# A change to a kernel

A Trainium2 kernel in Tile for eight cores. Each change is traced through the code before it is run; then its result is given, and at the end why.

## The inputs

From the reference program:

~~~python
kernel_name = 'mk_prb_d1_jaxref_r8_33c943'
~~~

The reference program's inputs, by name, type and shape, before any split over the cores:

~~~text
L0_attn_hidden_states: bfloat16 [16, 512, 128]
L0_attn_Wq: bfloat16 [128, 128]
L0_attn_bq: bfloat16 [128]
L0_attn_Wk: bfloat16 [32, 128]
L0_attn_bk: bfloat16 [32]
L0_attn_Wv: bfloat16 [32, 128]
L0_attn_bv: bfloat16 [32]
L0_attn_Wo: bfloat16 [128, 128]
L0_attn_bo: bfloat16 [128]
L0_ffn_w_gate: bfloat16 [352, 128]
L0_ffn_w_up: bfloat16 [352, 128]
L0_ffn_w_down: bfloat16 [128, 352]
~~~

## The kernel

This version passes the check below.

~~~python
import numpy as np
import ml_dtypes
import concourse.bass as bass
from concourse.libnrt import PhysicalAddress, get_dma_mask_from_physical, logical_to_physical_core_id
from concourse import mybir
DT = mybir.dt
F32, BF16, F16, U16, U32 = DT.float32, DT.bfloat16, DT.float16, DT.uint16, DT.uint32
A = mybir.AluOpType
AF = mybir.ActivationFunctionType
AX = mybir.AxisListType.X
SEQ, D, NB = 512, 128, 2
I, IB = 352, 22
EPS = 1e-5
SC = 1.0 / float(np.sqrt(8.0))
BETA = 2.0
DEN_LO = 1e-30
RAW_HI = 75.0 * float(np.sqrt(8.0))
ET = mybir.EngineType
def input_shard_spec():
    return {"L0_attn_hidden_states": (("core_a", "core_b", "hbm"), None, None)}
def _rope_table():
    inv = 1.0 / 10000.0 ** (np.arange(0, 8, 2, dtype=np.float32) / 8)
    pos = np.arange(SEQ, dtype=np.float32)
    ang = pos[:, None] * inv[None, :].astype(np.float32)
    s, c = np.sin(ang), np.cos(ang)
    t = np.concatenate([c, c, -s, s], -1).astype(np.float32)
    return np.ascontiguousarray(t.reshape(128, 4 * 16))
def kernel(tc, ins, outs):
    nc = tc.nc
    dve, act, pool, pe, sync = nc.vector, nc.scalar, nc.gpsimd, nc.tensor, nc.sync
    x_d = ins["L0_attn_hidden_states"]
    W = {k: ins["L0_attn_" + k] for k in ("Wq", "bq", "Wk", "bk", "Wv", "bv", "Wo", "bo")}
    wg_d, wu_d, wd_d = (ins["L0_ffn_w_" + k] for k in ("gate", "up", "down"))
    out_d = outs[0]
    ident_d = nc.inline_tensor(np.eye(128).astype(ml_dtypes.bfloat16), name="c_ident")
    rope_d = nc.inline_tensor(_rope_table(), name="c_rope")
    with (
        tc.tile_pool(name="const", bufs=1) as cp,
        tc.tile_pool(name="work", bufs=2) as wp,
        tc.tile_pool(name="psum", bufs=1, space=bass.MemoryType.PSUM) as pp,
    ):
        recv = cp.tile([128, 8, NB, 4, 128], BF16, name="recv")
        with tc.collective(replica_groups=[list(range(8))], shared_outs=[recv[:]], sems=3) as cc:
            if True:
                emit(tc, cc, cp, wp, pp, recv, nc, dve, act, pool, pe, sync, x_d, W, wg_d, wu_d, wd_d, out_d, ident_d, rope_d)
def emit(tc, cc, cp, wp, pp, recv, nc, dve, act, pool, pe, sync, x_d, W, wg_d, wu_d, wd_d, out_d, ident_d, rope_d):
    def side(shape, dt, name):
        return pp.tile(shape, dt, name=name, tag="side", bufs=2)
    def sring(name, shape=(128, 1024), dt=F32):
        return pp.tile(list(shape), dt, name=name, tag="S", bufs=2)
    ident = cp.tile([128, 128], BF16, name="ident")
    rope = cp.tile([128, 4, 16], F32, name="rope")
    xb = [cp.tile([128, 4, 128], BF16, name=f"xb{b}") for b in range(NB)]
    wq_sb = cp.tile([128, 128], BF16, name="wq_sb")
    wkv_sb = cp.tile([64, 128], BF16, name="wkv_sb")
    wo_sb = cp.tile([128, 128], BF16, name="wo_sb")
    b4 = cp.tile([4, 192], BF16, name="b4")
    bq4 = cp.tile([4, 128], BF16, name="bq4")
    bo1 = cp.tile([1, 128], BF16, name="bo1")
    wgu_sb = cp.tile([88, 8, 128], BF16, name="wgu_sb")
    wd_sb = cp.tile([128, I], BF16, name="wd_sb")
    def ld_x(b):
        sync.dma_start(out=xb[b][:], in_=x_d[b, :, :].rearrange("(p j) d -> p j d", j=4))
    def row4(v):
        return v[:].rearrange("(p n) -> p n", p=1).to_broadcast([4, v.shape[0]])
    warm = cp.tile([128, 1], F32, name="warm")
    dve.memset(warm[:], 0.0)
    act.activation(warm[:], warm[:], AF.Exp)
    ld_x(0)
    sync.dma_start(out=ident[:], in_=ident_d[:, :])
    sync.dma_start(out=wq_sb[:], in_=W["Wq"][:, :])
    sync.dma_start(out=wkv_sb[0:32, :], in_=W["Wk"][:, :])
    sync.dma_start(out=wkv_sb[32:64, :], in_=W["Wv"][:, :])
    sync.dma_start(out=rope[:], in_=rope_d[:, :].rearrange("p (j c) -> p j c", j=4))
    sync.dma_start(out=bq4[:], in_=row4(W["bq"]))
    sync.dma_start(out=b4[:, 128:160], in_=row4(W["bk"]))
    sync.dma_start(out=b4[:, 160:192], in_=row4(W["bv"]))
    sync.dma_start(out=wgu_sb[:, 0:4, :], in_=wg_d[:, :].rearrange("(c p) k -> p c k", p=88))
    sync.dma_start(out=wgu_sb[:, 4:8, :], in_=wu_d[:, :].rearrange("(c p) k -> p c k", p=88))
    ld_x(1)
    sync.dma_start(out=wd_sb[:], in_=wd_d[:, :])
    sync.dma_start(out=wo_sb[:], in_=W["Wo"][:, :])
    sync.dma_start(out=bo1[:], in_=W["bo"][:].rearrange("(p n) -> p n", p=1))
    mhalf = cp.tile([128, 4], F32, name="mhalf")
    cmat = cp.tile([128, 128], F32, name="cmat")
    ones = cp.tile([128, 128], BF16, name="ones")
    ones_f = cp.tile([128, 128], F32, name="ones_f")
    ident16 = cp.tile([128, 128], F16, name="ident16")
    ident4 = cp.tile([128, 128], F32, name="ident4")
    ones_pad = cp.tile([128, 56], BF16, name="ones_pad")
    q_pad = [cp.tile([128, 4, 16, 32], BF16, name=f"q_pad{b}") for b in range(NB)]
    k_pad = [cp.tile([128, 4, 4, 32], BF16, name=f"k_pad{b}") for b in range(NB)]
    vpad = [cp.tile([128, 4, 4, 56], BF16, name=f"vpad{b}") for b in range(NB)]
    def zero(eng, t, pat):
        eng.memset(t.rearrange(pat).bitcast(F32), 0.0)
    pool.memset(mhalf[:], -0.5)
    zero(dve, q_pad[0][:], "p j h d -> p (j h d)")
    dve.memset(cmat[:], BETA / (8.0 * SEQ))
    zero(pool, k_pad[0][:], "p j g d -> p (j g d)")
    zero(pool, vpad[0][:], "p j g d -> p (j g d)")
    pool.memset(k_pad[0][:, :, :, 8:9], 1.0)
    def late_consts():
        zero(pool, q_pad[1][:], "p j h d -> p (j h d)")
        zero(pool, k_pad[1][:], "p j g d -> p (j g d)")
        zero(pool, vpad[1][:], "p j g d -> p (j g d)")
        pool.memset(k_pad[1][:, :, :, 8:9], 1.0)
    wqkvT = cp.tile([128, 192], BF16, name="wqkvT")
    def centre(w, n, nm):
        acc = cp.tile([128, 1], F32, name=f"cacc_{nm}")
        junk = wp.tile([128, 128], BF16, name="cjunk")
        act.activation(junk[0:n, :], w[:], AF.Copy, scale=-1.0 / D, accum_out=acc[0:n, :])
        act.activation(w[:], w[:], AF.Identity, bias=acc[0:n, :])
    woT = cp.tile([128, 128], BF16, name="woT")
    def prep_wo():
        ps = side([128, 128], BF16, "wops")
        pe.transpose(ps[:], wo_sb[:], ident[:])
        dve.tensor_copy(woT[:], ps[:])
    brow4 = cp.tile([4, 4, 192], BF16, name="brow4")
    def prep_bias():
        act.copy(
            b4[:, 0:128].rearrange("p (h g d) -> p g h d", g=4, h=4), bq4[:].rearrange("p (g h d) -> p g h d", g=4, h=4)
        )
        for j in range(4):
            act.activation(brow4[:, j, :], b4[:], AF.Copy, scale=ident4[0:4, j : j + 1])
    wguT = cp.tile([128, 2, 352], F16, name="wguT")
    wdT = cp.tile([128, 3, 128], BF16, name="wdT")
    def grid_v(a, shape, nm):
        v = wp.tile(shape, F32, name=f"v_{nm}", tag="wv", bufs=3)
        dve.tensor_scalar(v[:].bitcast(U32), a.bitcast(U32), 0x7F800000, 0x00400000, A.bitwise_and, A.bitwise_or)
        dve.tensor_scalar(v[:], v[:], 1.5, float(2**22), A.max, A.mult)
        return v
    def grid_q(a, v):
        pool.tensor_tensor(a, a, v[:], A.add)
        pool.tensor_tensor(a, a, v[:], A.subtract)
    def wscale(src, shape_b, nm, mulfin):
        bm = wp.tile(shape_b, F32, name=f"bm_{nm}", tag="wbm")
        dve.tensor_reduce(bm[:], src, AX, A.max, apply_absolute_value=True)
        s = wp.tile(shape_b, F32, name=f"s_{nm}", tag="wsc")
        dve.tensor_scalar(s[:], bm[:], 1.0 / 6.0, 1e-12, A.mult, A.max)
        r = wp.tile(shape_b, F32, name=f"r_{nm}", tag="wr")
        dve.reciprocal(r[:], s[:])
        dve.tensor_scalar(r[:], r[:], 1.0 - 2.0**-21, None, A.mult)
        if mulfin != 1.0:
            dve.tensor_scalar(s[:], s[:], mulfin, None, A.mult)
        return s, r
    wq16, wst = {}, {}
    def w_scale(w):
        if w == "d":
            src, n, nb = wd_sb[:].rearrange("p (b i) -> p b i", i=16), 128, IB
        else:
            src, n, nb = wgu_sb[:, 4 * w : 4 * w + 4, :].rearrange("p c (b i) -> p (c b) i", i=16), 88, 32
        s, r = wscale(src, [n, nb], f"w{w}", 0.5 if w == "d" else 1.0)
        a = wp.tile([n, nb, 16], F32, name="wa", tag="wa", bufs=3)
        pool.tensor_tensor(a[:], src, r[:].unsqueeze(2).to_broadcast([n, nb, 16]), A.mult)
        wst[w] = (a, s, n, nb)
    def w_v(w):
        a, s, n, nb = wst[w]
        v = grid_v(a[:], [n, nb, 16], f"w{w}")
        grid_q(a[:], v)
        if w == "d":
            wq = wp.tile([128, 352], BF16, name="wdq", tag="wdq")
            o = wq[:].rearrange("p (i b) -> p b i", b=IB)
        else:
            wq = wp.tile([88, 4, 128], F16, name="wq16", tag="wq16")
            o = wq[:].rearrange("p c (b i) -> p (c b) i", i=16)
        pool.tensor_tensor(o, a[:], s[:].unsqueeze(2).to_broadcast([n, nb, 16]), A.mult)
        wq16[w] = wq
    def w_tr(w):
        ps = side([128, 352], F16, "wgps")
        for c in range(4):
            pe.transpose(ps[:, 88 * c : 88 * c + 88], wq16[w][:, c, :], ident16[0:88, 0:88])
        dve.tensor_copy(wguT[:, w, :].rearrange("p (i b) -> p i b", b=IB), ps[:].rearrange("p (b i) -> p i b", i=16))
    def wd_tr():
        ps = side([128, 3, 128], BF16, "wdps")
        for c, n in enumerate((128, 128, 96)):
            pe.transpose(ps[0:n, c, :], wq16["d"][:, 128 * c : 128 * c + n], ident[:])
        dve.tensor_copy(wdT[:, 0:2, :], ps[:, 0:2, :])
        dve.tensor_copy(wdT[0:96, 2, :], ps[0:96, 2, :])
    st = [dict() for _ in range(NB)]
    def front(b, fast):
        S = st[b]
        xps = side([128, 512], BF16, "xps")
        for j in range(4):
            pe.transpose(xps[:, 128 * j : 128 * j + 128], xb[b][:, j, :], ident[:])
        stats = wp.tile([128, 4, 6], F32, name="stats")
        mv = cp.tile([128, 4, 2], F32, name=f"mv{b}")
        for j in range(4):
            dve.bn_stats(stats[:, j, :], xb[b][:, j, :])
        for j in range(4):
            dve.bn_aggr(mv[:, j, :], stats[:, j, :])
        ve = wp.tile([128, 4], F32, name="ve")
        dve.tensor_scalar(ve[:], mv[:, :, 1], EPS, None, A.add)
        rstd = cp.tile([128, 4], F32, name=f"rstd{b}")
        pool.tensor_tensor(rstd[:], ve[:], mhalf[:], A.pow)
        sd = wp.tile([128, 4], BF16, name="sd")
        pool.tensor_tensor(sd[:], ve[:], rstd[:], A.mult)
        rp = wp.tile([128, 4, 16], F32, name="rp")
        pool.tensor_tensor(rp[:], rope[:], rstd[:].unsqueeze(2).to_broadcast([128, 4, 16]), A.mult)
        S.update(mv=mv, rstd=rstd)
        if fast:
            dve.tensor_copy(ident4[:], ident[:])
            centre(wq_sb, 128, "q")
        xT = wp.tile([128, 512], BF16, name="xT")
        (act.copy if fast else dve.tensor_copy)(xT[:], xps[:])
        if fast:
            centre(wkv_sb, 64, "kv")
            ps = side([128, 192], BF16, "wps")
            pe.transpose(ps[:, 0:128], wq_sb[:], ident[:])
            pe.transpose(ps[:, 128:192], wkv_sb[:], ident[0:64, 0:64])
            act.copy(
                wqkvT[:, 0:128].rearrange("p (h g d) -> p g h d", g=4, h=4),
                ps[:, 0:128].rearrange("p (g h d) -> p g h d", g=4, h=4),
            )
            act.copy(wqkvT[:, 128:192], ps[:, 128:192])
            prep_bias()
            xcentre(b)
            xq_a(b)
            pool.tensor_copy(ident16[:], ident[:])
            late_consts()
        yield
        yield
        yield
        yield
        sps = side([4, 128], BF16, "sps4")
        pe.transpose(sps[:], sd[:], ident[:])
        sdT = wp.tile([4, 128], BF16, name="sdT")
        (act.copy if fast else dve.tensor_copy)(sdT[:], sps[:])
        yield
        yield
        if fast:
            t = sring("qkvps", (128, 4, 256))
            parts = [(t, 0, 4)]
        else:
            parts = [(None, 0, 2), (None, 2, 2)]
        t1 = wp.tile([128, 4, 20, 8], BF16, name="t1")
        t2 = wp.tile([128, 4, 20, 8], BF16, name="t2")
        for t, j0, nj in parts:
            if t is None:
                t = side([128, 2, 256], F32, "qkvps1")
            for j in range(nj):
                pe.matmul(
                    t[:, j, 0:192], xT[:, 128 * (j0 + j) : 128 * (j0 + j) + 128], wqkvT[:], start=(j % 2 == 0),
                    stop=False, skip_group_check=True,
                )
            for j in range(nj):
                pe.matmul(
                    t[:, j, 0:192], sdT[:], brow4[:, j0 + j, :], start=False, stop=(j % 2 == 1), skip_group_check=True
                )
            js = slice(j0, j0 + nj)
            qk = t[:, :, 0:160].rearrange("p j (h d) -> p j h d", d=8)
            for lo, hi in ((16, 20), (0, 16)) if fast else ((0, 20),):
                n = hi - lo
                dve.tensor_tensor(
                    t1[:, js, lo:hi, :], qk[:, :, lo:hi, :], rp[:, js, 0:8].unsqueeze(2).to_broadcast([128, nj, n, 8]),
                    A.mult,
                )
                for o in range(2):
                    dve.tensor_tensor(
                        t2[:, js, lo:hi, 4 * o : 4 * o + 4], qk[:, :, lo:hi, 1 - o :: 2],
                        rp[:, js, 8 + 4 * o : 12 + 4 * o].unsqueeze(2).to_broadcast([128, nj, n, 4]), A.mult,
                    )
                if fast and lo:
                    k_add(b, t1, t2, dve)
            if fast:
                for j in range(4):
                    act.activation(
                        vpad[b][:, j, :, 24:32], t[:, j, 160:192].rearrange("p (g d) -> p g d", d=8), AF.Copy,
                        scale=rstd[:, j : j + 1],
                    )
            else:
                dve.tensor_tensor(
                    vpad[b][:, js, :, 24:32], t[:, :, 160:192].rearrange("p j (g d) -> p j g d", d=8),
                    rstd[:, js].unsqueeze(2).unsqueeze(2).to_broadcast([128, nj, 4, 8]), A.mult,
                )
            yield
            yield
            yield
        if not fast:
            k_add(b, t1, t2, dve)
        dve.tensor_tensor(q_pad[b][:, :, :, 0:8], t1[:, :, 0:16, :], t2[:, :, 0:16, :], A.add)
        yield
        yield
        yield
        ss = wp.tile([128, 4, 20], F32, name="ss")
        kps = side([128, 4], F32, "kps")
        kr = wp.tile([128, 4], F32, name="kr")
        dve.tensor_reduce(ss[:, :, 16:20], k_pad[b][:, :, :, 0:8], AX, A.add, apply_absolute_value=True)
        for j in range(4):
            pe.matmul(kps[:], cmat[:], ss[:, j, 16:20], start=(j == 0), stop=(j == 3))
        kT = cp.tile([128, 512], BF16, name=f"kT{b}")
        qT = cp.tile([128, 4, 512], BF16, name=f"qT{b}")
        kq = side([128, 512], BF16, "kTps")
        for j in range(4):
            pe.transpose(kq[:, 128 * j : 128 * j + 128], k_pad[b][:, j, :, :], ident[:])
        (act.copy if fast else dve.tensor_copy)(kT[:], kq[:])
        dve.tensor_reduce(ss[:, :, 0:16], q_pad[b][:, :, :, 0:8], AX, A.add, apply_absolute_value=True)
        dve.tensor_scalar(kr[:], kps[:], -1.0, None, A.mult)
        dve.tensor_tensor(
            q_pad[b][:, :, :, 8].rearrange("p j (h g) -> p j h g", g=4),
            ss[:, :, 0:16].rearrange("p j (h g) -> p j h g", g=4),
            kr[:].unsqueeze(1).unsqueeze(1).to_broadcast([128, 4, 4, 4]),
            A.mult,
        )
        S.update(kT=kT, qT=qT)
        yield
        yield
        yield
        for h in range(4):
            q_tr(b, h, act.copy if fast and h % 2 else dve.tensor_copy)
            yield
            yield
    def k_add(b, t1, t2, eng):
        eng.tensor_tensor(k_pad[b][:, :, :, 0:8], t1[:, :, 16:20, :], t2[:, :, 16:20, :], A.add)
    def q_tr(b, h, cpy):
        qT = st[b]["qT"]
        ps = side([128, 512], BF16, "qTps")
        for j in range(4):
            pe.transpose(
                ps[:, 128 * j : 128 * j + 128], q_pad[b][:, j, 4 * h : 4 * h + 4, :], ident[:]
            )
        cpy(qT[:, h, :], ps[:])
    def mk_units(b):
        u = [(0, (h,), 0, 512) for h in range(4)]
        if b == 0:
            return u + [(j, (h,), 0, 512) for j in range(1, 4) for h in range(4)]
        for lo in (0, 256):
            u += [(j, (2 * hp, 2 * hp + 1), lo, 256) for j in range(1, 4) for hp in range(2)]
        return u
    units = [mk_units(b) for b in range(NB)]
    NSPEC = 7
    def s_mm(b, n, g, o):
        S = st[b]
        j, hs, lo, w = units[b][n]
        r = S["qT"][32 * g : 32 * g + 32, hs[0] : hs[0] + len(hs), lo : lo + w]
        pe.matmul(
            o, S["kT"][32 * g : 32 * g + 32, 128 * j : 128 * j + 128], r, start=True, stop=True, tile_position=(32 * g, 0)
        )
    def pv(b, n, g, P):
        j, hs, lo, w = units[b][n]
        half, gg = g // 2, g % 2
        bank = st[b]["XY"][half]
        nq, dq = (gg, 2 + gg) if half == 0 else (2 + gg, gg)
        last = n == len(units[b]) - 1
        for i, h in enumerate(hs):
            o = 24 - 8 * h
            for pos, wgt in ((nq, vpad[b][:, j, g, o : o + 32]), (dq, ones_pad[:, o : o + 32])):
                pe.matmul(
                    bank[32 * pos : 32 * pos + 32, lo : lo + w], wgt, P[:, i * w : i * w + w], start=(n == 0), stop=last,
                    skip_group_check=True, tile_position=(0, 32 * pos),
                )
    halves = [(b, n, half) for b in range(NB) for n in range(len(units[b])) for half in range(2)]
    def attention():
        pend = []
        def flush(k):
            for _ in range(min(k, len(pend))):
                b, n, half, P = pend.pop(0)
                if n == 0 and half == 0:
                    st[b]["XY"] = [pp.tile([128, 512], F32, name=f"{nm}{b}", tag=nm) for nm in "XY"]
                for gg in range(2):
                    pv(b, n, 2 * half + gg, P[:, 512 * gg : 512 * gg + 512])
        def s_half(k):
            b, n, half = halves[k]
            t = sring("sps")
            for gg in range(2):
                s_mm(b, n, 2 * half + gg, t[:, 512 * gg : 512 * gg + 512])
            return t
        cur = s_half(0)
        for k, (b, n, half) in enumerate(halves):
            P = wp.tile([128, 1024], BF16, name="P", tag="P", bufs=10)
            act.activation(P[:], cur[:], AF.Exp, scale=SC)
            pend.append((b, n, half, P))
            nxt = s_half(k + 1) if k + 1 < len(halves) else None
            while pend[0][0] != b:
                flush(1)
            late = b == 1 and n < 3
            if late:
                if len(pend) > 6:
                    flush(1)
            else:
                flush(max(0, min(2, len(pend) - 1)))
            cur = nxt
            if n == NSPEC - 1 and half == 1:
                flush(len(pend))
                repair(b, k + 1, cur)
            yield k
        flush(len(pend))
        yield len(halves)
    def check_high(b):
        S = st[b]
        sq = wp.tile([128, 4, 20, 8], BF16, name="sq")
        pool.tensor_tensor(sq[:, :, 16:20, :], k_pad[b][:, :, :, 0:8], k_pad[b][:, :, :, 0:8], A.mult)
        pool.tensor_tensor(sq[:, :, 0:16, :], q_pad[b][:, :, :, 0:8], q_pad[b][:, :, :, 0:8], A.mult)
        yield
        s2 = wp.tile([128, 4, 20], F32, name="s2")
        dve.tensor_reduce(s2[:], sq[:], AX, A.add)
        km = wp.tile([128, 4], F32, name="km")
        dve.tensor_reduce(km[:], s2[:, :, 16:20].rearrange("p j g -> p g j"), AX, A.max)
        yield
        ps = side([128, 128], F32, "kmps")
        pe.transpose(ps[0:4, :], km[:], ident4[:])
        kx = wp.tile([4, 4], F32, name="kx")
        dve.tensor_reduce(kx[:, 0:1], ps[0:4, :], AX, A.max)
        dve.tensor_scalar(kx[:], ident4[0:4, 0:4], kx[:, 0:1], None, A.mult)
        yield
        ps2 = side([128, 4], F32, "kmps2")
        pe.matmul(ps2[:], ones_f[0:4, :], kx[:], start=True, stop=True)
        k2 = wp.tile([128, 4], F32, name="k2")
        dve.tensor_scalar(k2[:], ps2[:], 1.02, None, A.mult)
        u2 = wp.tile([128, 4, 16], F32, name="u2")
        dve.tensor_tensor(
            u2[:].rearrange("p j (h g) -> p j h g", g=4),
            s2[:, :, 0:16].rearrange("p j (h g) -> p j h g", g=4),
            k2[:].unsqueeze(1).unsqueeze(1).to_broadcast([128, 4, 4, 4]),
            A.mult,
        )
        c2 = wp.tile([128, 4, 16], F32, name="c2")
        dve.tensor_scalar(c2[:], q_pad[b][:, :, :, 8], -1.0, RAW_HI, A.mult, A.add)
        dve.tensor_tensor(c2[:], c2[:], c2[:], A.mult)
        dve.tensor_tensor(u2[:], u2[:], c2[:], A.is_gt)
        fl = cp.tile([128, 2], F32, name=f"fl{b}")
        dve.tensor_reduce(fl[:, 0:1], u2[:].rearrange("p j h -> p (j h)"), AX, A.max)
        S["fl"] = fl
        yield
    def check_low(b):
        S = st[b]
        mn = wp.tile([128, 1], F32, name="mn")
        dve.tensor_reduce(mn[64:128, :], S["XY"][0][64:128, :], AX, A.min)
        dve.tensor_reduce(mn[0:64, :], S["XY"][1][0:64, :], AX, A.min)
        dve.tensor_scalar(S["fl"][:, 1:2], mn[:], DEN_LO, None, A.is_lt)
    def check_flag(b):
        S = st[b]
        ps = side([1, 2], F32, "flps")
        pe.matmul(ps[:], ones_f[:, 0:1], S["fl"][:], start=True, stop=True)
        m = wp.tile([1, 1], F32, name="flm")
        dve.tensor_reduce(m[:], ps[:], AX, A.max)
        fi = cp.tile([1, 1], DT.int32, name=f"fi{b}")
        dve.tensor_scalar(fi[:], m[:], 1.0, None, A.min)
        S["fi"] = fi
    def repair(b, k, cur):
        S = st[b]
        r = nc.values_load(S["fi"][0:1, 0:1], engines=(ET.PE, ET.Activation, ET.DVE), min_val=0, max_val=1)
        with tc.If(r != 0):
            mx = wp.tile([128, 4, 16], F32, name="mx", bufs=1)
            for j in range(4):
                for h in range(4):
                    for g in range(4):
                        ps = side([128, 512], F32, "mxps")
                        pe.matmul(
                            ps[:], S["qT"][32 * g : 32 * g + 8, h, 128 * j : 128 * j + 128],
                            S["kT"][32 * g : 32 * g + 8, :], start=True, stop=True, tile_position=(32 * g, 0),
                        )
                        dve.tensor_reduce(mx[:, j, 4 * h + g : 4 * h + g + 1], ps[:], AX, A.max)
            dve.tensor_scalar(q_pad[b][:, :, :, 8], mx[:], -1.0, None, A.mult)
            for h in range(4):
                q_tr(b, h, dve.tensor_copy)
            for n in range(NSPEC):
                for g in range(4):
                    ps = side([128, 512], F32, "redo")
                    s_mm(b, n, g, ps[:])
                    P = wp.tile([128, 512], BF16, name="Pr")
                    act.activation(P[:], ps[:], AF.Exp, scale=SC)
                    pv(b, n, g, P[:])
            bb, n, half = halves[k]
            for gg in range(2):
                s_mm(bb, n, 2 * half + gg, cur[:, 512 * gg : 512 * gg + 512])
    def evacuate(b, lo, w):
        S = st[b]
        X, Y = S["XY"]
        sl = slice(lo, lo + w)
        den = wp.tile([128, w], F32, name="den", tag=f"den{w}")
        num = wp.tile([128, w], F32, name="num", tag=f"num{w}")
        dve.tensor_copy(den[0:64, :], X[64:128, sl])
        dve.tensor_copy(num[0:64, :], X[0:64, sl])
        dve.tensor_copy(den[64:128, :], Y[0:64, sl])
        dve.tensor_copy(num[64:128, :], Y[64:128, sl])
        return den, num
    def ctx(b, lo, w, dn, eng):
        S = st[b]
        den, num = dn
        cT = wp.tile([128, w], BF16, name="cT", tag=f"cT{w}")
        for o in range(0, w, 128):
            dve.reciprocal(den[:, o : o + 128], den[:, o : o + 128])
            eng.tensor_tensor(cT[:, o : o + 128], num[:, o : o + 128], den[:, o : o + 128], A.mult)
        S[f"cT{lo}"] = cT
    def grid16(a, shape, nm):
        v = wp.tile(shape, F16, name=f"v16_{nm}", tag=f"v16_{nm}")
        dve.tensor_scalar(v[:].bitcast(U16), a.bitcast(U16), 0x7C00, 0x0200, A.bitwise_and, A.bitwise_or)
        dve.tensor_scalar(v[:], v[:], 1.5, 512.0, A.max, A.mult)
        t = wp.tile(shape, F16, name=f"t16_{nm}", tag=f"t16_{nm}")
        dve.tensor_tensor(t[:], a, v[:], A.add)
        dve.tensor_tensor(t[:], t[:], v[:], A.subtract)
        return t
    def xcentre(b):
        S = st[b]
        xc = wp.tile([128, 4, 128], F32, name="xc")
        for j in range(4):
            dve.tensor_scalar(xc[:, j, :], xb[b][:, j, :], S["mv"][:, j, 0:1], None, A.subtract)
        x4 = xc[:].rearrange("p j (b i) -> p j b i", i=16)
        bm = wp.tile([128, 4, 8], F32, name="xbm")
        dve.tensor_reduce(bm[:], x4, AX, A.max, apply_absolute_value=True)
        S.update(x4=x4, bm=bm)
    def xq_a(b):
        S = st[b]
        rstd, x4, bm = S["rstd"], S["x4"], S["bm"]
        rb = rstd[:].unsqueeze(2).to_broadcast([128, 4, 8])
        s = wp.tile([128, 4, 8], F32, name="xs")
        pool.tensor_tensor(s[:], bm[:], rb, A.mult)
        dve.tensor_scalar(s[:], s[:], 1.0 / 6.0, 1e-12, A.mult, A.max)
        r = wp.tile([128, 4, 8], F32, name="xr")
        dve.reciprocal(r[:], s[:])
        pool.tensor_tensor(r[:], r[:], rb, A.mult)
        a = wp.tile([128, 4, 8, 16], F32, name="xa")
        pool.tensor_tensor(a[:], x4, r[:].unsqueeze(3).to_broadcast([128, 4, 8, 16]), A.mult)
        S.update(xa=a, xs=s)
    def xq_v(b):
        S = st[b]
        a, s = S["xa"], S["xs"]
        v = grid_v(a[:], [128, 4, 8, 16], "x")
        grid_q(a[:], v)
        xq = wp.tile([128, 4, 8, 16], F16, name="xq")
        pool.tensor_tensor(xq[:], a[:], s[:].unsqueeze(3).to_broadcast([128, 4, 8, 16]), A.mult)
        S["xq"] = xq
    def xq_tr(b):
        S = st[b]
        ps = side([128, 512], F16, "xqps")
        for j in range(4):
            pe.transpose(ps[:, 128 * j : 128 * j + 128], S["xq"][:, j, :, :].rearrange("p b i -> p (b i)"), ident16[:])
        xqT = wp.tile([128, 512], F16, name="xqT")
        dve.tensor_copy(xqT[:], ps[:])
        S["xqT"] = xqT
    def gate_up(b, j):
        S = st[b]
        if j == 0:
            S["h2"] = wp.tile([128, 4, 352], F32, name="h2")
        gp, up = (side([128, 352], F32, nm) for nm in ("gps", "ups"))
        for w, t in ((0, gp), (1, up)):
            pe.matmul(t[:], S["xqT"][:, 128 * j : 128 * j + 128], wguT[:, w, :], start=True, stop=True)
        th = wp.tile([128, 352], F32, name="th")
        act.activation(th[:], gp[:], AF.Tanh, scale=0.5)
        dve.scalar_tensor_tensor(th[:], th[:], 1.0, gp[:], A.add, A.mult)
        dve.tensor_tensor(S["h2"][:, j, :], th[:], up[:], A.mult)
    def h_scale(b, j0, nj):
        S = st[b]
        h2 = S["h2"][:, j0 : j0 + nj, :]
        if j0 == 0:
            S["hq"] = wp.tile([128, 4, 352], BF16, name="hq")
        bm = wp.tile([128, nj, IB], F32, name="hbm")
        dve.tensor_reduce(bm[:], h2.rearrange("p j (i b) -> p j b i", b=IB), AX, A.max, apply_absolute_value=True)
        s = wp.tile([128, nj, IB], F32, name="hs")
        dve.tensor_scalar(s[:], bm[:], 1.0 / 6.0, 2e-12, A.mult, A.max)
        r = wp.tile([128, nj, IB], F32, name="hr")
        dve.reciprocal(r[:], s[:])
        a = wp.tile([128, nj, 352], F16, name="ha")
        pool.tensor_tensor(
            a[:].rearrange("p j (i b) -> p j i b", b=IB),
            h2.rearrange("p j (i b) -> p j i b", b=IB),
            r[:].unsqueeze(2).to_broadcast([128, nj, 16, IB]),
            A.mult,
        )
        sb = wp.tile([128, nj, IB], BF16, name="hsb")
        dve.tensor_copy(sb[:], s[:])
        S[f"ha{j0}"] = (a, sb)
    def h_v(b, j0, nj):
        S = st[b]
        a, sb = S[f"ha{j0}"]
        q = grid16(a[:], [128, nj, 352], "h")
        pool.tensor_tensor(
            S["hq"][:, j0 : j0 + nj, :].rearrange("p j (i b) -> p j i b", b=IB),
            q[:].rearrange("p j (i b) -> p j i b", b=IB),
            sb[:].unsqueeze(2).to_broadcast([128, nj, 16, IB]),
            A.mult,
        )
    def hq_tr(b, c):
        S = st[b]
        if c == 0:
            S["hqT"] = wp.tile([128, 3, 512], BF16, name="hqT")
        n = (128, 128, 96)[c]
        ps = side([128, 512], BF16, "hqps")
        for j in range(4):
            pe.transpose(ps[0:n, 128 * j : 128 * j + 128], S["hq"][:, j, 128 * c : 128 * c + n], ident[:])
        dve.tensor_copy(S["hqT"][0:n, c, :], ps[0:n, :])
    out_sb = [cp.tile([128, 4, 128], BF16, name=f"out_sb{b}") for b in range(NB)]
    def final_base(b, js):
        S = st[b]
        ps = side([128, 4, 128], F32, "fps")
        for j in js:
            mm = lambda l, r, s=False: pe.matmul(ps[:, j, :], l, r, start=s, stop=False, skip_group_check=True)
            mm(ident[:], xb[b][:, j, :], j == js[0])
            mm(ones[0:1, :], bo1[:])
            for c, n in enumerate((128, 128, 96)):
                mm(S["hqT"][0:n, c, 128 * j : 128 * j + 128], wdT[0:n, c, :])
        return ps
    def final_wo(b, js, ps, cpy):
        cT = st[b][f"cT{128 * js[0]}"]
        for i, j in enumerate(js):
            pe.matmul(
                ps[:, j, :], cT[:, 128 * i : 128 * i + 128], woT[:], start=False, stop=(j == js[-1]), skip_group_check=True
            )
        cpy(out_sb[b][:, js[0] : js[-1] + 1, :], ps[:, js[0] : js[-1] + 1, :])
    def send(b, js, sem):
        jl, jh = js[0], js[-1] + 1
        for arm in tc.SwitchCoreId([ET.Pool], n=256):
            rank = arm.logical % 8
            dst = logical_to_physical_core_id(arm.logical - rank, arm.node_id_4)
            to = PhysicalAddress.from_phys(dst, node_id=arm.node_id_4)
            mask = get_dma_mask_from_physical(arm.pa.phys, dst)
            cc.remote_dma(
                recv[:, rank, b, jl:jh, :], out_sb[b][:, jl:jh, :], remote_sem=cc.sems[sem], pid=to.pnc,
                routing_id=to.rid, dma_engine_mask=mask,
            )
            if rank == 0:
                total = 0
                for r in range(8):
                    src = logical_to_physical_core_id(arm.logical + r, arm.node_id_4)
                    total += bin(get_dma_mask_from_physical(src, dst)).count("1")
                cc.wait_inc(cc.sems[sem], total, acquire=[recv[:, :, b, jl:jh, :]])
    pid = sync.partition_id()
    def store(b, js):
        jl, jh = js[0], js[-1] + 1
        dst = out_d[:, :, :].rearrange("(r b) (p j) d -> b p r j d", b=NB, j=4)[b]
        with tc.If(pid == 0):
            for r in (0, 4):
                sync.dma_start(
                    out=dst[:, r : r + 4, jl:jh, :].rearrange("p r j d -> p r (j d)"),
                    in_=recv[:, r : r + 4, b, jl:jh, :].rearrange("p r j d -> p r (j d)"),
                )
    def chain_ffn():
        xq_v(0)
        w_scale(0)
        yield 1
        w_scale(1)
        yield 4
        w_v(0)
        xq_tr(0)
        yield 2
        w_v(1)
        yield 5
        w_tr(0)
        yield 5
        w_tr(1)
        yield 1
        for j in range(4):
            gate_up(0, j)
            yield 2
            if j == 1:
                h_scale(0, 0, 2)
        h_v(0, 0, 2)
        h_scale(0, 2, 2)
        yield 1
        xcentre(1)
        yield 2
        h_v(0, 2, 2)
        xq_a(1)
        yield 3
        xq_v(1)
        w_scale("d")
        for c in range(3):
            yield 1
            hq_tr(0, c)
        yield 1
        w_v("d")
        xq_tr(1)
        yield 2
        for j in range(4):
            gate_up(1, j)
            yield 2
            if j == 1:
                h_scale(1, 0, 2)
                wd_tr()
        h_v(1, 0, 2)
        h_scale(1, 2, 2)
        yield 3
        h_v(1, 2, 2)
    def chain_b():
        yield
        yield from check_high(0)
        yield from front(1, False)
        prep_wo()
        yield
        yield from check_high(1)
    def steps(gen):
        for v in gen:
            for _ in range(v or 1):
                yield
    with tc.manual_schedule():
        for _ in front(0, True):
            pass
    tc.no_sync_barrier()
    dve.memset(ones_f[:], 1.0)
    dve.memset(ones[:], 1.0)
    dve.memset(ones_pad[:], 0.0)
    dve.memset(ones_pad[:, 24:32], 1.0)
    with tc.manual_schedule(engines={ET.PE, ET.Activation}):
        chains = [steps(chain_b()), steps(chain_ffn())]
        A_js, B_js = [0, 1], [2, 3]
        dn = {}
        for k in attention():
            if k in (9, 41):
                check_low(k // 32)
            if k in (11, 43):
                check_flag(k // 32)
            if k == 33:
                dn[0] = evacuate(0, 0, 512)
            if k == 36:
                ctx(0, 0, 512, dn[0], pool)
            if k == 46:
                fin0 = final_base(0, range(4))
            if k == 47:
                final_wo(0, range(4), fin0, dve.tensor_copy)
                send(0, range(4), 0)
                store(0, range(4))
            if k == 54:
                dn[1] = evacuate(1, 0, 256)
                ctx(1, 0, 256, dn[1], dve)
            if k == 53:
                for c in range(3):
                    hq_tr(1, c)
            if k == 57:
                finA = final_base(1, A_js)
            if k == 59:
                final_wo(1, A_js, finA, dve.tensor_copy)
                send(1, A_js, 1)
                store(1, A_js)
            if k == 61:
                finB = final_base(1, B_js)
            for c in chains:
                next(c, None)
        for c in chains:
            for _ in c:
                pass
        dn[2] = evacuate(1, 256, 256)
        ctx(1, 256, 256, dn[2], dve)
        final_wo(1, B_js, finB, act.copy)
        send(1, B_js, 2)
        store(1, B_js)
~~~

## The check

Each version is built for the chip and then run in the instruction-level simulator with its race detector on. The run must end, and the outputs must be finite and agree with the reference within bounds. A version can fail by a data race, a semaphore race, a deadlock, NaN or inf, wrong values, a read of memory that it has not written, or a refusal by the build. The simulator fills memory that was never written with NaN and refuses most reads of bytes that still belong to an earlier tile. Tile gives a tile its slot at its first write; tiles of one tag take their slots in the order in which the code first writes them, while other ready work may be reordered; a deadlock over slots is found when the kernel is built. The race detector takes semaphore waits and drains, with what follows from them, as order. Queue order serves between TensorE's matmuls and transposes, except in the row-tile case below; on another engine it does not order a compute instruction's write after an earlier compute instruction's read, whatever the distance. It also counts as data races, when nothing orders them, two engines on one PSUM bank and 32-partition quadrant, reads included; two matmuls from different row tiles of one tiling mode into one bank and quadrant; and two Pool instructions in which different Q7 cores both read or both write the same 16 partitions, the cores being counted from each operand's start partition. A wait on an engine's compute instruction covers its earlier compute instructions. Most reads of SBUF or PSUM bytes last written under another tensor's name are refused, padding included.

## Change 1, to the kernel above

~~~diff
--- before.py
+++ after.py
@@ -89,21 +89,23 @@
     ident4 = cp.tile([128, 128], F32, name="ident4")
     ones_pad = cp.tile([128, 56], BF16, name="ones_pad")
     q_pad = [cp.tile([128, 4, 16, 32], BF16, name=f"q_pad{b}") for b in range(NB)]
-    k_pad = [cp.tile([128, 4, 4, 32], BF16, name=f"k_pad{b}") for b in range(NB)]
+    k_pad = [cp.tile([128, 4, 2, 4, 32], BF16, name=f"k_pad{b}") for b in range(NB)]
     vpad = [cp.tile([128, 4, 4, 56], BF16, name=f"vpad{b}") for b in range(NB)]
     def zero(eng, t, pat):
         eng.memset(t.rearrange(pat).bitcast(F32), 0.0)
     pool.memset(mhalf[:], -0.5)
     zero(dve, q_pad[0][:], "p j h d -> p (j h d)")
     dve.memset(cmat[:], BETA / (8.0 * SEQ))
-    zero(pool, k_pad[0][:], "p j g d -> p (j g d)")
+    zero(pool, k_pad[0][:], "p j r g d -> p (j r g d)")
     zero(pool, vpad[0][:], "p j g d -> p (j g d)")
-    pool.memset(k_pad[0][:, :, :, 8:9], 1.0)
+    for r in range(2):
+        pool.memset(k_pad[0][:, :, r, r::2, 8:9], 1.0)
     def late_consts():
         zero(pool, q_pad[1][:], "p j h d -> p (j h d)")
-        zero(pool, k_pad[1][:], "p j g d -> p (j g d)")
+        zero(pool, k_pad[1][:], "p j r g d -> p (j r g d)")
         zero(pool, vpad[1][:], "p j g d -> p (j g d)")
-        pool.memset(k_pad[1][:, :, :, 8:9], 1.0)
+        for r in range(2):
+            pool.memset(k_pad[1][:, :, r, r::2, 8:9], 1.0)
     wqkvT = cp.tile([128, 192], BF16, name="wqkvT")
     def centre(w, n, nm):
         acc = cp.tile([128, 1], F32, name=f"cacc_{nm}")
@@ -113,7 +115,11 @@
     woT = cp.tile([128, 128], BF16, name="woT")
     def prep_wo():
         ps = side([128, 128], BF16, "wops")
-        pe.transpose(ps[:], wo_sb[:], ident[:])
+        wop = wp.tile([128, 128], BF16, name="wop")
+        dve.tensor_copy(
+            wop[:].rearrange("p (r a c) -> p a r c", r=2, a=2), wo_sb[:].rearrange("p (a r c) -> p a r c", r=2, a=2)
+        )
+        pe.transpose(ps[:], wop[:], ident[:])
         dve.tensor_copy(woT[:], ps[:])
     brow4 = cp.tile([4, 4, 192], BF16, name="brow4")
     def prep_bias():
@@ -284,15 +290,20 @@
         ss = wp.tile([128, 4, 20], F32, name="ss")
         kps = side([128, 4], F32, "kps")
         kr = wp.tile([128, 4], F32, name="kr")
-        dve.tensor_reduce(ss[:, :, 16:20], k_pad[b][:, :, :, 0:8], AX, A.add, apply_absolute_value=True)
+        for r in range(2):
+            dve.tensor_reduce(
+                ss[:, :, 16 + r : 20 : 2], k_pad[b][:, :, r, r::2, 0:8], AX, A.add, apply_absolute_value=True
+            )
         for j in range(4):
             pe.matmul(kps[:], cmat[:], ss[:, j, 16:20], start=(j == 0), stop=(j == 3))
-        kT = cp.tile([128, 512], BF16, name=f"kT{b}")
+        kT = cp.tile([128, 2, 512], BF16, name=f"kT{b}")
         qT = cp.tile([128, 4, 512], BF16, name=f"qT{b}")
-        kq = side([128, 512], BF16, "kTps")
-        for j in range(4):
-            pe.transpose(kq[:, 128 * j : 128 * j + 128], k_pad[b][:, j, :, :], ident[:])
-        (act.copy if fast else dve.tensor_copy)(kT[:], kq[:])
+        for r in range(2):
+            kq = side([128, 512], BF16, "kTps")
+            for j in range(4):
+                pe.transpose(kq[:, 128 * j : 128 * j + 128], k_pad[b][:, j, r, :, :], ident[:])
+            (act.copy if fast else dve.tensor_copy)(kT[:, r, :], kq[:])
+            yield
         dve.tensor_reduce(ss[:, :, 0:16], q_pad[b][:, :, :, 0:8], AX, A.add, apply_absolute_value=True)
         dve.tensor_scalar(kr[:], kps[:], -1.0, None, A.mult)
         dve.tensor_tensor(
@@ -310,7 +321,10 @@
             yield
             yield
     def k_add(b, t1, t2, eng):
-        eng.tensor_tensor(k_pad[b][:, :, :, 0:8], t1[:, :, 16:20, :], t2[:, :, 16:20, :], A.add)
+        for r in range(2):
+            eng.tensor_tensor(
+                k_pad[b][:, :, r, r::2, 0:8], t1[:, :, 16 + r : 20 : 2, :], t2[:, :, 16 + r : 20 : 2, :], A.add
+            )
     def q_tr(b, h, cpy):
         qT = st[b]["qT"]
         ps = side([128, 512], BF16, "qTps")
@@ -331,13 +345,14 @@
     def s_mm(b, n, g, o):
         S = st[b]
         j, hs, lo, w = units[b][n]
-        r = S["qT"][32 * g : 32 * g + 32, hs[0] : hs[0] + len(hs), lo : lo + w]
+        p0 = 64 * (g // 2)
+        r = S["qT"][p0 : p0 + 64, hs[0] : hs[0] + len(hs), lo : lo + w]
         pe.matmul(
-            o, S["kT"][32 * g : 32 * g + 32, 128 * j : 128 * j + 128], r, start=True, stop=True, tile_position=(32 * g, 0)
+            o, S["kT"][p0 : p0 + 64, g % 2, 128 * j : 128 * j + 128], r, start=True, stop=True, tile_position=(p0, 0)
         )
     def pv(b, n, g, P):
         j, hs, lo, w = units[b][n]
-        half, gg = g // 2, g % 2
+        half, gg = g % 2, g // 2
         bank = st[b]["XY"][half]
         nq, dq = (gg, 2 + gg) if half == 0 else (2 + gg, gg)
         last = n == len(units[b]) - 1
@@ -357,12 +372,12 @@
                 if n == 0 and half == 0:
                     st[b]["XY"] = [pp.tile([128, 512], F32, name=f"{nm}{b}", tag=nm) for nm in "XY"]
                 for gg in range(2):
-                    pv(b, n, 2 * half + gg, P[:, 512 * gg : 512 * gg + 512])
+                    pv(b, n, 2 * gg + half, P[:, 512 * gg : 512 * gg + 512])
         def s_half(k):
             b, n, half = halves[k]
             t = sring("sps")
             for gg in range(2):
-                s_mm(b, n, 2 * half + gg, t[:, 512 * gg : 512 * gg + 512])
+                s_mm(b, n, 2 * gg + half, t[:, 512 * gg : 512 * gg + 512])
             return t
         cur = s_half(0)
         for k, (b, n, half) in enumerate(halves):
@@ -388,7 +403,9 @@
     def check_high(b):
         S = st[b]
         sq = wp.tile([128, 4, 20, 8], BF16, name="sq")
-        pool.tensor_tensor(sq[:, :, 16:20, :], k_pad[b][:, :, :, 0:8], k_pad[b][:, :, :, 0:8], A.mult)
+        for r in range(2):
+            kk = k_pad[b][:, :, r, r::2, 0:8]
+            pool.tensor_tensor(sq[:, :, 16 + r : 20 : 2, :], kk, kk, A.mult)
         pool.tensor_tensor(sq[:, :, 0:16, :], q_pad[b][:, :, :, 0:8], q_pad[b][:, :, :, 0:8], A.mult)
         yield
         s2 = wp.tile([128, 4, 20], F32, name="s2")
@@ -447,7 +464,7 @@
                         ps = side([128, 512], F32, "mxps")
                         pe.matmul(
                             ps[:], S["qT"][32 * g : 32 * g + 8, h, 128 * j : 128 * j + 128],
-                            S["kT"][32 * g : 32 * g + 8, :], start=True, stop=True, tile_position=(32 * g, 0),
+                            S["kT"][32 * g : 32 * g + 8, g % 2, :], start=True, stop=True, tile_position=(32 * g, 0),
                         )
                         dve.tensor_reduce(mx[:, j, 4 * h + g : 4 * h + g + 1], ps[:], AX, A.max)
             dve.tensor_scalar(q_pad[b][:, :, :, 8], mx[:], -1.0, None, A.mult)
@@ -462,7 +479,7 @@
                     pv(b, n, g, P[:])
             bb, n, half = halves[k]
             for gg in range(2):
-                s_mm(bb, n, 2 * half + gg, cur[:, 512 * gg : 512 * gg + 512])
+                s_mm(bb, n, 2 * gg + half, cur[:, 512 * gg : 512 * gg + 512])
     def evacuate(b, lo, w):
         S = st[b]
         X, Y = S["XY"]
@@ -532,13 +549,17 @@
         S = st[b]
         if j == 0:
             S["h2"] = wp.tile([128, 4, 352], F32, name="h2")
-        gp, up = (side([128, 352], F32, nm) for nm in ("gps", "ups"))
-        for w, t in ((0, gp), (1, up)):
-            pe.matmul(t[:], S["xqT"][:, 128 * j : 128 * j + 128], wguT[:, w, :], start=True, stop=True)
+        gp = side([128, 352], F32, "gps")
+        xT = S["xqT"][:, 128 * j : 128 * j + 128]
+        pe.matmul(gp[:], xT, wguT[:, 0, :], start=True, stop=True)
+        yield
         th = wp.tile([128, 352], F32, name="th")
         act.activation(th[:], gp[:], AF.Tanh, scale=0.5)
+        up = side([128, 352], F32, "ups")
+        pe.matmul(up[:], xT, wguT[:, 1, :], start=True, stop=True)
         dve.scalar_tensor_tensor(th[:], th[:], 1.0, gp[:], A.add, A.mult)
         dve.tensor_tensor(S["h2"][:, j, :], th[:], up[:], A.mult)
+        yield
     def h_scale(b, j0, nj):
         S = st[b]
         h2 = S["h2"][:, j0 : j0 + nj, :]
@@ -640,8 +661,7 @@
         w_tr(1)
         yield 1
         for j in range(4):
-            gate_up(0, j)
-            yield 2
+            yield from gate_up(0, j)
             if j == 1:
                 h_scale(0, 0, 2)
         h_v(0, 0, 2)
@@ -662,8 +682,7 @@
         xq_tr(1)
         yield 2
         for j in range(4):
-            gate_up(1, j)
-            yield 2
+            yield from gate_up(1, j)
             if j == 1:
                 h_scale(1, 0, 2)
                 wd_tr()
@@ -712,9 +731,8 @@
             if k == 54:
                 dn[1] = evacuate(1, 0, 256)
                 ctx(1, 0, 256, dn[1], dve)
-            if k == 53:
-                for c in range(3):
-                    hq_tr(1, c)
+            if k in (51, 53, 55):
+                hq_tr(1, (k - 51) // 2)
             if k == 57:
                 finA = final_base(1, A_js)
             if k == 59:
~~~

### Trace

**Step 1. Hunks in order.**
- `k_pad` gains a copy axis r of 2, [128,4,2,4,32], with new zero patterns and strided ones memsets.
- `prep_wo` adds a work tile `wop`, a permuted copy of `wo_sb`, before the transpose.
- `front`: two strided reduces into `ss`, `kT` becomes [128,2,512], two `kTps` tiles of tag side, two extra yields.
- `k_add` becomes two strided adds.
- `s_mm` contracts 64 rows at `p0 = 64 * (g // 2)` with `kT` copy g % 2.
- `pv`, `flush`, `s_half` and the end of `repair` renumber: half = g % 2, gg = g // 2.
- `check_high` has two strided products; `repair` indexes `kT` by g % 2.
- `gate_up` becomes a generator, with `gps` alive across a yield and `ups` written later; the callers use `yield from`.
- `hq_tr(1, c)` moves to k = 51, 53, 55.

**Step 2. Which rows of k_pad are nonzero?** The whole tile is zeroed. For r=0 the slices `r::2` are g = 0, 2; for r=1 they are g = 1, 3. `k_add` fills d 0:8 there from `t1[:, :, 16 + r : 20 : 2, :]`, heads 16, 18 or 17, 19, which are the same g. The ones at d = 8 go to the same groups. The APs are [128,4,2,8] on both sides, with steps inside the partition only. All 128 columns of each (j, r) are written before the transpose `k_pad[b][:, j, r, :, :]`.

**Step 3. Does a 64-row contraction mix two groups?** For g=1: p0=0, copy 1. `kT[0:64, 1]` holds zeros in rows 0:32 (g=0) and k of g=1 in rows 32:64. For g=2: p0=64, copy 0, with rows 96:128 zero. The unwanted q rows, with their shift in row 8, meet zeros, and `q_pad` was zeroed, so those rows are finite. The score of each g is unchanged.

**Step 4. Row tiles and banks.** In `s_half`, gg=0 is g = half at rows 0:64 into the first 512 fp32 (one bank); gg=1 is g = 2+half at rows 64:128 into the second bank. The same row tile always serves the same bank, and ring reuse waits for the `Exp` that read it. The rewrite of `cur` in `repair` uses the same mapping. K=64 starting at partition 0 or 64 agrees with `tile_position=(p0, 0)`; the Trainium skill's TensorE page asks that the position match the operands' start partitions. In `redo` and `mxps` a slot's next row tile waits for the ACT or DVE read.

**Step 5. Does the context order still match Wo?** P block gg of half holds g = 2·gg + half, and `pv(b, n, 2 * gg + half, …)` recovers half and gg. X numerators: pos 0 is g0, pos 1 is g2; Y numerators: pos 2 is g1, pos 3 is g3. Denominators of X sit at pos 2, 3 and of Y at pos 0, 1, as `evacuate` pairs them. So cT blocks are g0, g2, g1, g3. `wop` block 2r+a takes `wo_sb` block 2a+r: blocks 0, 2, 1, 3. They agree, inside each 32 the 8h+d order is untouched, and `wop` is wholly written. Each XY quadrant still gets its `start` at n=0.

**Step 6. Norm and check arithmetic.** `ss[:, :, 16 + r : 20 : 2]` fills 16, 18 then 17, 19, so the matmul on 16:20 reads written fp32. `sq` fills the same way. In `repair`, `kT[32g:32g+8, g % 2]` is the nonzero copy. All Pool operands start at partition 0, so each core keeps its own partitions.

**Step 7. Do the two extra yields put a read before its write?** chain_b: check_high(0) covers k=1..4, front(1) starts at k=5, sdT at 9, parts at 11 and 14, q and k adds at 17. kps and the first kTps come at 20, the second at 21, `S.update(kT=kT, qT=qT)` at 22, `q_tr` h=0..3 at 25, 27, 29, 31. The first b=1 score is `s_half(32)`, called at k=31 before the chains step; it needs h=0 only, written at 25. h=3 is first needed by `s_half(38)` at k=37. prep_wo runs at 33 and check_high(1) ends at 37, before `check_low` at 41. All hold.

**Step 8. The side ring, two slots: can kps across two yields deadlock?** chain_ffn: gate_up(0,0) puts gp at k=18 and up at 19; j=1 at 20, 21; j=3 ends at 25. At k=20 kps takes A and the first kTps B; gp1 takes B after the kT copy on DVE. At k=21 the second kTps needs a slot. gp1 leaves when the `scalar_tensor_tensor` has run, which needs only tanh; tanh stands on ACT behind Exp 21, whose scores were issued at k=20. kps leaves when `kr` has run, a DVE instruction needing only the kps matmuls; DVE is free in this section. Neither release depends on a PE instruction behind the waiting transposes. up1 follows after the kT copy. No cycle.

**Step 9. The same in front(0), all engines manual.** kps holds a slot until `kr`, written after both kTps. The first kTps is released by its `act.copy`, before the second in code, so the second can have that slot; if it took kps's, DVE reaches `kr` without it. Per-engine order and whole code order both proceed.

**Step 10. gp across an If.** The first repair is at k=13, before any gate_up. For b=1: gp at 38, 40, 42, 44 and up at 39, 41, 43, 45. Repair(1) is in the body of k=45, so gp3 occupies a slot through the If and its tanh comes after. Inside, every `mxps`, `qTps` and `redo` tile is released by its own reader before another is needed, so one slot suffices. `flps` at 43 shares with gp2 only. At 46 fin0 has up3 beside it, released by DVE.

**Step 11. The moved hq_tr.** `h_v(1, 2, 2)` is emitted at k=49; transposes at 51, 53, 55 fill `hqT` c=0..2 before `finA` at 57. The c=0 call creates the tile.

**Step 12. Space.** Growth is about 4.5 KiB per partition: 2 KiB for `k_pad`, 2 KiB for `kT`, 0.5 KiB for `wop`. Small; PSUM tags are unchanged.

**Step 13. Weighing.** No fault survived. The riskiest new access is the second kTps transpose at k=21 with kps and gp1 holding both side slots; `dve.scalar_tensor_tensor(th[:], th[:], 1.0, gp[:], A.add, A.mult)` and the `kr` line release them without PE. Next is gp3 across the repair If. The forecast is a pass, with the remaining doubt on slots at build time.

Verdict before the run: it passes the check (chance of passing: 79 in 100).

### Result

The version deadlocked.

~~~text
concourse.bass_interp.DeadlockException: Deadlock detected!
Tile mxps_1606 (needed by I-1604, BassTileConditionalBlock from kernel.py::459) is waiting for a slot of tag 'side' of pool 'psum' (bufs=2); only 1 of that tag's slots is held (by gps_1569), but this control-flow block can't start until as many are free as its body uses.
If the tiles on a line above must be live at the same time, raise bufs= for their tag or give some of them another tag.
Core 0, ins I-2018, InstActivation from kernel.py::557 deadlocked waiting for instruction I-1604, BassTileConditionalBlock from kernel.py::459 to start in instruction I-2018
Core 0, ins I-2020, InstMatmult from kernel.py::559 deadlocked waiting for instruction I-1604, BassTileConditionalBlock from kernel.py::459 to start in instruction I-2020
Core 0, ins I-2020, InstMatmult from kernel.py::559 deadlocked waiting for instruction I-2008, InstMatmult from kernel.py::350 to start in instruction I-2020
Core 0, ins I-2021, InstTensorScalarPtr from kernel.py::560 deadlocked waiting for instruction I-2018, InstActivation from kernel.py::557 to complete in instruction I-2021
Core 0, ins I-2022, InstTensorTensor from kernel.py::561 deadlocked waiting for instruction I-2021, InstTensorScalarPtr from kernel.py::560 to complete in instruction I-2022
Core 0, ins I-2022, InstTensorTensor from kernel.py::561 deadlocked waiting for instruction I-2020, InstMatmult from kernel.py::559 to complete in instruction I-2022
Core 0, ins I-2022, InstTensorTensor from kernel.py::561 deadlocked waiting for instruction I-2008, InstMatmult from kernel.py::350 to start in instruction I-2022
Core 0, ins I-2024, InstActivation from kernel.py::385 deadlocked waiting for instruction I-2016, InstMatmult from kernel.py::350 to complete in instruction I-2024
Core 0, ins I-2024, InstActivation from kernel.py::385 deadlocked waiting for instruction I-2015, InstMatmult from kernel.py::350 to complete in instruction I-2024
[cut]
~~~

## Trying a fix

Step 10 of the trace saw gp3 held through the repair If and judged one slot enough. The message refutes that: `mxps_1606` belongs to I-1604, the block from kernel.py::459, which cannot start until both slots of tag side are free, and `gps_1569` holds one. The repair must supply both.

~~~diff
--- before.py
+++ after.py
@@ -683,4 +683,6 @@
         yield 2
         for j in range(4):
+            if j == 3:
+                yield 1
             yield from gate_up(1, j)
             if j == 1:
~~~

The last `gps` is now written in the chain step of k=45, after the If, and its `ups` at 46, so no side tile spans a repair. New is `fin0` between the two: `ups` must take the slot of `gps`, freed by tanh and a DVE instruction that need nothing later on PE. The last `h_v` moves to 50, still before the transposes at 51. A race or slot fault hidden by the deadlock is the main doubt. Chance of passing: 83 in 100.

The patched version passed the check.

The run confirms the cause: moving the last `gps` of b=1 past the repair block was enough, and no race or second slot fault appeared behind the deadlock. The patched version was not run on a chip. The patch cures the fault for the check. It gives up one step of lead for the last `gps` and the `ups`, `h_scale` and `h_v` behind it. The split `gate_up` and the rest of the change stay.

## Why change 1 failed

The rule is in the message: the block "can't start until as many are free as its body uses". Tag `side` has `bufs=2`, and the body of `repair` uses both. The held slot comes free only after the tanh and the `scalar_tensor_tensor`, and `tc.manual_schedule(engines={ET.PE, ET.Activation})` keeps that tanh behind the block. Before the change `gate_up` issued both matmuls and every reader in one step, ahead of the If.

On a chip. The build stops while the instructions are being ordered, so no program exists and nothing reaches a chip.

The trace in hindsight. Step 10 reached the place and its count was right: "gp3 occupies a slot through the If and its tanh comes after." It then closed with "so one slot suffices", which treats the If body like straight code that takes slots as they come free. That the block may start with one slot of two was assumed, not checked.

Tile schedules an If as one discrete unit that cannot be interleaved with outside instructions, so a slot that an outside reader must free cannot come free once the block has begun. The many `side` tiles in `repair` and the manual Activation order were both printed. Step 13 ranked this place only second, behind the k=21 transposes. The step counts of Step 7 stand, and the patched version keeps the growth that Step 12 counted.

To carry over. When a change keeps a tile alive across a yield under manual order, check each trip on which a conditional block is emitted between its write and its last reader: where the block's tiles of that tag are all first written in its body, as here, the block needs as many slots of that tag free at its start as its body uses, not just one to rotate through.
